# A change to a kernel

A Trainium2 kernel in raw Bass. Each change is traced through the code before it is run; then its result is given, and at the end why.

## The inputs

From the reference program:

~~~python
kernel_name = 'mk_flamingo_gated_d4_seqx_r4_7c7bfb'
~~~

The reference program's inputs, by name, type and shape:

~~~text
x: float32 [4, 512, 256]
ctx_1024: float32 [4, 1024, 256]
mask_BxSxS2_bf1: bool [4, 512, 1024]
g_xattn: float32 [4]
g_ffn: float32 [4]
L0_xattn_wq: float32 [256, 256]
L0_xattn_bq: float32 [256]
L0_xattn_wk: float32 [256, 256]
L0_xattn_bk: float32 [256]
L0_xattn_wv: float32 [256, 256]
L0_xattn_bv: float32 [256]
L0_xattn_wo: float32 [256, 256]
L0_xattn_bo: float32 [256]
L0_ffn_w1: float32 [1024, 256]
L0_ffn_b1: float32 [1024]
L0_ffn_w2: float32 [256, 1024]
L0_ffn_b2: float32 [256]
L1_xattn_Wq: float32 [16, 256, 16]
L1_xattn_bq: float32 [16, 16]
L1_xattn_Wk: float32 [16, 256, 16]
L1_xattn_bk: float32 [16, 16]
L1_xattn_Wv: float32 [16, 256, 16]
L1_xattn_bv: float32 [16, 16]
L1_xattn_Wo: float32 [256, 256]
L1_xattn_bo: float32 [256]
L1_ffn_kernel: bfloat16 [256, 256]
L1_ffn_input_scale: float32 [1]
L1_ffn_kernel_scale: float32 [1]
L1_ffn_bias: bfloat16 [256]
L2_xattn_W: float32 [256, 256]
L2_xattn_b: float32 [256]
L2_ffn_W_r: float32 [256, 256]
L2_ffn_W_k: float32 [256, 256]
L2_ffn_W_v: float32 [256, 256]
L2_ffn_mu_r: float32 [256]
L2_ffn_mu_k: float32 [256]
L3_xattn_Wq: float32 [256, 256]
L3_xattn_bq: float32 [256]
L3_xattn_Wk: float32 [256, 256]
L3_xattn_bk: float32 [256]
L3_xattn_Wv: float32 [256, 256]
L3_xattn_bv: float32 [256]
L3_xattn_Wo: float32 [256, 256]
L3_xattn_bo: float32 [256]
L3_ffn_Wqkv: float32 [6, 256, 3072]
L3_ffn_q_scale: float32 [6, 64]
L3_ffn_k_scale: float32 [6, 64]
L3_ffn_Wo: float32 [6, 1024, 256]
L3_ffn_ln_g: float32 [6, 256]
L3_ffn_ln_b: float32 [6, 256]
L3_ffn_W1: float32 [6, 256, 1364]
L3_ffn_b1: float32 [6, 1364]
L3_ffn_W2: float32 [6, 682, 256]
L3_ffn_b2: float32 [6, 256]
~~~

## The kernel

This version passes the check below. Parts that the changes do not touch are left out, as marked.

~~~python
from contextlib import ExitStack
import numpy as np
import concourse.bass as bass
from concourse import mybir
ALU = mybir.AluOpType
ACT = mybir.ActivationFunctionType
AX = mybir.AxisListType
F32 = mybir.dt.float32
F32R = mybir.dt.float32r
BF16 = mybir.dt.bfloat16
FP8 = mybir.dt.float8e4
U8 = mybir.dt.uint8
I32 = mybir.dt.int32
P = 128
B, S, S2, D = 4, 512, 1024, 256
C = D // P
H = 16
HD = D // H
QT = S // P
KT = S2 // P
G4 = H // 4
FF0 = 1024 // P
PAD = 8
ROW = PAD + S
# ... lines 25 to 32 stand in the diff
HT = -(-HID // P)
VECS = {}
_n = 0
for _name, _w in (
# ... lines 37 to 50 left out
        self.parts, self.count, self.nth, self.place, self.now = list(parts), {}, {}, {}, 0
        for i, (stage, u) in enumerate(self.parts):
# ... lines 53 to 57 left out
        for self.now, (stage, u) in enumerate(self.parts):
# ... lines 59 to 76 left out
        self.engine, self.met = engine, {}
    def wait_ge(self, sem, value):
        if self.met.get(sem.name, 0) < value:
            self.engine.wait_ge(sem, value)
            self.met[sem.name] = value
# ... lines 82 to 90 left out
UNITS = [(L, b) for L in (0, 1, 3) for b in range(B)]
# ... lines 92 to 94 left out
def first_order():
    turn = {}
    def put(t, *parts):
        turn.setdefault(t, []).extend(parts)
    for n in range(len(GROUPS)):
        u = GROUPS[n]
        if n:
            put(16 * n - 12 if n > 2 else -1, ("st", u))
    for n, (L, b) in enumerate(UNITS):
        for i in range(64):
            g, j = i // 16, i % 16
            put(64 * n + i, ("M", (L, b, g, j // QT, j % QT)))
# ... lines 107 to 114 stand in the diff
            put(t + LAG + 18, ("T", (L, b, g)))
            for i in range(QT):
                put(t + LAG + 20 + i, ("R", (L, b, g, i)))
        for k in range(KT // 2):
            put(64 * n + LAG - 9 + 4 * k if n else -1, ("va", (L, b, k)))
        put(64 * n + LAG + 73, ("wo", (L, b, 0)))
        put(64 * n + LAG + (79 if n < 5 or 8 < n < 11 else 75), ("wo", (L, b, 1)))
# ... lines 122 to 141 left out
    def middle(b):
# ... lines 143 to 145 left out
        for c, at in enumerate(((3, 4, 5, 6), (7, 8, 9, 10))):
# ... lines 147 to 150 left out
        tiles = [(b, qt) for qt in range(QT)]
        out += steps("s2", tiles, (29, 33, 37, 41)) + steps("s3", tiles, (30, 34, 38, 42))
        out += steps("t2", tiles, (32, 36, 40, 44)) + steps("v2", tiles, (35, 39, 43, 45))
        out += norm_at("f2", (46, 48, 50, 51)) + [(52, [("mw", b)]), (53, [("mx", b)])]
# ... lines 155 to 161 stand in the diff
            6: middle(0), 7: middle(1), 8: middle(2), 9: middle(3), 10: spread(last_norm(0)), 11: spread(last_norm(1))}
    put(64 * 5 + 40, ("wl", "L2_ff"), ("wl", "L2_att"))
    for i in range(4):
        put(64 * 5 + 50 + i, ("qw", i))
    put(-3, ("wl", "L0_att"))
    turns = [(-3, x) for _, x in project(0, 0)]
    turns.insert(next(i for i, (t, x) in enumerate(turns) if ("pk", (0, 0, 2)) in x) + 1, (-3, [("st", GROUPS[0]), ("xi", 0), ("wl", "L0_o"), ("wl", "L0_ff")]))
# ... lines 169 to 179 left out
    for t, x in turns:
        put(t, *x)
    return Order(p for t in sorted(turn) for p in turn[t])
def first_part(nc, a, at, s):
    tensor, vector, scalar, gpsimd, sync = nc.tensor, nc.vector, nc.scalar, nc.gpsimd, nc.sync
    PE, V, A, G, SP = at.PE, at.V, at.A, at.G, at.SP
    X, gates, vec, sm, psum, tokens = at.X, at.gates, at.vec, at.sm, at.psum, at.tokens
# ... lines 187 to 194 stand in the diff
    at.over = S_["cp_dve"]
    parts_out = [s(f"parts_out{i}") for i in range(3)]
    stack_in = [s(f"stack_in{i}") for i in range(3)]
    shift_in = [s(f"shift_in{i}") for i in range(4)]
    kept = [s(f"kept{b}") for b in range(B)]
    mask_in = [s(f"mask_in{i}") for i in range(2)]
    step = at.step
    with ExitStack() as p1:
# ... lines 203 to 209 stand in the diff
        bias_b = psb("bias_b", [P, C], BF16)
# ... lines 211 to 223 stand in the diff
        sums = psb("sums", [P, S])
        stat2 = psb("stat2", [P, 4])
# ... lines 226 to 233 stand in the diff
        eo = arena[:, 1536:3584].rearrange("p (c n) -> p c n", c=C)
        ex = arena[:, 3584:4608].rearrange("p (c n) -> p c n", c=C)
        ctok = arena[:, 4608:6656].rearrange("p (t n) -> p t n", t=KT)
        pr2 = arena[:, 6656:7680].rearrange("p (k n) -> p k n", k=2)
# ... lines 238 to 241 left out
        qwork = [arena[:, 4608 + i * S:4608 + (i + 1) * S] for i in range(4)]
        xq = arena[:, 6656:7424].bitcast(BF16).rearrange("p (c n) -> p c n", c=3)
        yq = arena[:, 7680:8192].bitcast(BF16)
        magnitudes = hidden
        ff_slot = lambda i: w_ff[:, i * S:(i + 1) * S]
        sign_at = lambda i: {0: 2, 2: 2, 1: 3, 3: 3, 4: 5, 5: 6, 6: 5, 7: 6}[i]
# ... lines 248 to 257 stand in the diff
        PAIRED = {"M": "M_dve", "E": "E_act", "s2": "s2_act", "t2": "t2_act"}
        def leaves(p, table):
            return [(p, table[p[0]])] if p[0] in table else []
        def takes(p, table):
            return [p] if p[0] in table else []
        def work_opens(p):
            stage, u = p
            names = {"ln0": [("ln", u, 0)], "ln1": [("ln", u, 1)], "pj": [("f", u)], "r2": [("sg", u)]}
# ... lines 266 to 272 stand in the diff
                   lambda p: takes(p, CLOSES) + ([("acc", p[1][:3])] if p[0] == "PV" and p[1][3] == 0 else []),
                   lambda p: leaves(p, CLOSES) + ([(("acc", p[1]), "T_act")] if p[0] == "T" else []))
        two = plan(order, (0, 2, 4), lambda p: takes(p, PAIRED), lambda p: leaves(p, PAIRED))
        works = plan(order, range(3), work_opens, work_closes)
        def bank(key):
            return psum[:, one[key][0], :]
        def pair(key):
            return psum[:, two[key][0]:two[key][0] + 2, :]
        def buf(key):
            return work[:, works[key][0], :]
# ... lines 283 to 286 left out
        at_ = order.at
        norms = [u for stage, u in order.parts if stage == "ln1"]
        def norm_left(L, b):
            if L in (0, 1, 3):
                return "pj_pe", "pj", (L, b, 3)
            return {"f0": ("f0a_pe", "f0a", (b, FF0 - 1)), "f1": ("q1_dve", "q1", (b, 1)), "x2": ("ep_pe", "ep", (b, 1, 2)),
                    "f2": ("mx_dve", "mx", b), "n": ("cp_dve", "cp", b)}[L]
        def x_after(L, b):
            return {0: None, "f0": ("wo_dve", "wo", (0, b, 1)), 1: ("f0b_dve", "f0b", (b, 1)), "f1": ("wo_dve", "wo", (1, b, 1)),
                    "x2": ("m1_dve", "m1", (b, 1)), "f2": ("v2_dve", "v2", (b, QT - 1)), 3: ("r3_dve", "r3", (b, 1)),
# ... lines 297 to 304 stand in the diff
            for stage, u in order.walk():
                if stage == "ln1":
                    PE.wait_ge(S_["ln0_pool"], at_("ln0", u))
                    left(one, ("ln1", u), PE)
                    tensor.matmul(bank(("ln1", u)), ones_mean[:, :], buf(("ln", u, 0)), start=True, stop=True).then_inc(S_["ln1_pe"], 1)
                elif stage == "ln2":
                    PE.wait_ge(S_["ln1_pool"], at_("ln1", u))
                    left(one, ("ln2", u), PE)
                    for tt in range(QT):
                        ins = tensor.matmul(bank(("ln2", u))[:, tt:tt + 1], buf(("ln", u, 0))[:, tt * P:(tt + 1) * P], ones_mean[:, 0:1],
                                            start=True, stop=True)
                    ins.then_inc(S_["ln2_pe"], 1)
                elif stage == "ln3":
                    PE.wait_ge(S_["ln2_pool"], at_("ln2", u))
# ... lines 319 to 323 left out
                    ins.then_inc(S_["ln3_pe"], 1)
                elif stage == "pj":
                    L, b, j = u
                    kind, m, n = JOBS[j]
                    PE.wait_ge(S_["ln3_dve"], at_("ln3", (L, b)))
# ... lines 329 to 334 left out
                        ins = tensor.matmul(bank(("pj", u)), w[:, c, m * P:(m + 1) * P], src[c], start=c == 0, stop=c == C - 1)
                    ins.then_inc(S_["pj_pe"], 1)
                elif stage == "va":
                    L, b, k2 = u
                    left(one, ("va", u), PE)
                    for k in range(2):
                        kt = 2 * k2 + k
                        for c in range(C):
                            ins = tensor.matmul(bank(("va", u))[:, k * D:(k + 1) * D], cx[:, c, kt * P:(kt + 1) * P], wv[:, c, :],
                                                start=c == 0, stop=c == C - 1)
                    ins.then_inc(S_["va_pe"], 1)
                elif stage == "M":
                    L, b, g, h, qt = u
                    n = group_of[L, b, g]
                    PE.wait_ge(stack_in[n % 3], STACK_DMAS * (n // 3 + 1))
# ... lines 350 to 379 stand in the diff
                    L, b, g, kt = u
                    PE.wait_ge(S_["va_dve"], at_("va", (L, b, kt // 2)))
                    PE.wait_ge(S_["E_act"], at_("E", (L, b, g, kt, 1)))
                    acc = ("acc", (L, b, g))
                    if kt == 0:
                        left(one, acc, PE)
                    for h in range(4):
                        pr = probs[:, tile_of((L, b, g, kt, h // 2)) % 6, h % 2, :]
                        ins = tensor.matmul(bank(acc)[32 * h:32 * h + 32, :], values[:, kt, 4 * g + h, :], pr,
                                            start=kt == 0, stop=kt == KT - 1)
                    ins.then_inc(S_["PV_pe"], 1)
                elif stage == "wo":
                    L, b, m = u
                    PE.wait_ge(S_["wo_in"], 16 * (1 + (0, 1, 3).index(L)))
# ... lines 394 to 400 stand in the diff
                    left(one, ("bP", u), PE)
                    n = D if u == 2 else S
                    chunks = [magnitudes[:, i, j * n:(j + 1) * n] for i in MEANS[u] for j in range(S // n)]
                    for i, part in enumerate(chunks):
                        ins = tensor.matmul(bank(("bP", u))[:, 0:n], ones_mean[:, :], part, start=i == 0, stop=i == len(chunks) - 1)
                    ins.then_inc(S_["bP_pe"], 1)
                elif stage == "f0a":
                    b, i = u
                    PE.wait_ge(S_["bS_pool"], 8)
                    PE.wait_ge(S_["ln3_dve"], at_("ln3", ("f0", b)))
# ... lines 411 to 439 left out
                elif stage == "s2":
                    b, qt = u
# ... lines 442 to 455 left out
                elif stage == "v2":
                    b, qt = u
# ... lines 458 to 511 left out
        def vector_program():
# ... lines 513 to 516 left out
            for stage, u in order.walk():
                if stage == "ln1":
# ... lines 519 to 521 left out
                    if i:
                        sem, st, w = norm_left(*norms[i - 1])
# ... lines 524 to 529 left out
                    vector.tensor_scalar(ln_stats[:, 0, :], bank(("ln2", u))[:, 0:QT], EPS, None, ALU.add).then_inc(S_["ln2_dve"], 1)
                elif stage == "ln3":
# ... lines 532 to 534 left out
                    ins.then_inc(S_["ln3_dve"], 1)
                elif stage == "va":
                    L, b, k2 = u
                    n = unit_of[L, b]
                    if n:
                        V.wait_ge(S_["PV_pe"], at_("PV", UNITS[n - 1] + (3, 2 * k2 + 1)))
                    V.wait_ge(S_["va_pe"], at_("va", u))
# ... lines 542 to 545 left out
                    ins.then_inc(S_["va_dve"], 1)
                elif stage == "mc":
# ... lines 548 to 550 left out
                    if b and i < 4:
                        V.wait_ge(S_["M_dve"], at_("M", (1, b - 1, 3, 3, i)))
                    elif b:
                        V.wait_ge(S_["E_pe"], at_("E", (1, b - 1, 3, 2 * (i - 4) + 1, 1)))
                    dst = masks_q if i < 4 else masks_k
                    vector.tensor_scalar(dst[:, i % 4 * S2:(i % 4 + 1) * S2], mask_u8[:, j % 2, :], -1.0, -MASKED,
                                         ALU.add, ALU.mult).then_inc(S_["mc_dve"], 1)
                elif stage == "M":
                    L, b, g, h, qt = u
                    n = group_of[L, b, g]
# ... lines 561 to 579 stand in the diff
                    step.join()
                    step(vector.tensor_tensor(mx[:, 32:48], mx[:, 16:32], mx[:, 16:32], ALU.subtract))
                    step.join()
                    vector.tensor_tensor(mx[:, 0:16], mx[:, 0:16], mx[:, 32:48], ALU.add).then_inc(S_["sha_dve"], 1)
# ... lines 584 to 595 stand in the diff
                    V.wait_ge(S_["T_act"], at_("T", u))
                    if group_of[u]:
                        V.wait_ge(S_["T_pool"], group_of[u])
                    step(vector.stream_shuffle(sums[:, :], outs[:, g, :], [16 + i % 16 for i in range(32)]))
                elif stage == "R":
# ... lines 601 to 605 left out
                    if i == QT - 1:
                        ins.then_inc(S_["R_dve"], 1)
                elif stage == "wo":
                    L, b, m = u
                    V.wait_ge(S_["wo_act"], at_("wo", u))
                    vector.tensor_tensor(tokens(b, m), tokens(b, m), added[:, :], ALU.add).then_inc(S_["wo_dve"], 1)
# ... lines 612 to 655 left out
                elif stage == "s2":
                    b, qt = u
# ... lines 658 to 666 left out
                elif stage == "v2":
                    b, qt = u
# ... lines 669 to 681 left out
                elif stage == "mx":
                    b = u
                    step.join()
                    for i, mu in enumerate(("mu_r", "mu_k")):
                        for c in range(C):
                            dst = mixed[:, 2 * i + c, :]
# ... lines 688 to 714 left out
                elif stage == "cp":
                    b = u
                    V.wait_ge(kept[b], 16 * C)
                    V.wait_ge(S_["ln3_dve"], at_("ln3", ("n", b)))
# ... lines 719 to 721 left out
        def scalar_program():
            for stage, u in order.walk():
                if stage == "ln1":
                    A.wait_ge(S_["ln1_dve"], at_("ln1", u))
# ... lines 726 to 728 left out
                    ins.then_inc(S_["ln1_act"], 1)
                elif stage == "pj":
                    L, b, j = u
                    kind, m, n = JOBS[j]
                    i = at_("pj", u) - 1
                    bias, scale = (sm(f"L{L}_bq4", m), 0.25) if kind == "q" else (vec(f"L{L}_bk", m), 1.0)
                    A.wait_ge(S_["pj_pe"], at_("pj", u))
                    left(works, ("f", u), A)
                    f = buf(("f", u))
                    scalar.activation(f, bank(("pj", u)), ACT.Identity, bias=bias, scale=scale).then_inc(S_["pj_f"], 1)
                    A.wait_ge(S_["pj_f"], at_("pj", u))
# ... lines 740 to 749 stand in the diff
                    if i > 5:
                        A.wait_ge(S_["PV_pe"], (i - 6) // 2 + 1)
                    scalar.activation(probs[:, i % 6, :, :], pair(("E", u)), ACT.Exp).then_inc(S_["E_act"], 1)
                elif stage == "T":
                    L, b, g = u
                    n = group_of[u]
                    A.wait_ge(S_["PV_pe"], at_("PV", (L, b, g, KT - 1)))
                    if n > 3:
                        A.wait_ge(S_["wo_pe"], at_("wo", UNITS[n // 4 - 1] + (1,)))
                    scalar.activation(outs[:, g, :], bank(("acc", (L, b, g))), ACT.Copy).then_inc(S_["T_act"], 1)
                elif stage == "wo":
                    L, b, m = u
                    A.wait_ge(S_["wo_pe"], at_("wo", u))
                    added_left(A)
                    scalar.activation(added[:, :], bank(("wo", u)), ACT.Identity, bias=sm(f"L{L}_gbo", m),
                                      scale=gates[:, L:L + 1]).then_inc(S_["wo_act"], 1)
                elif stage == "bA":
                    A.wait_ge(S_["ff_in"], 16)
                    scalar.activation(magnitudes[:, u, :], ff_slot(u), ACT.Abs).then_inc(S_["bA_act"], 1)
                elif stage == "bP":
                    n, extra = (D, D / (FF0 * P)) if u == 2 else (S, 1.0)
                    A.wait_ge(S_["bP_pe"], at_("bP", u))
                    scalar.activation(magnitudes[:, MEANS[u][0], 0:n], bank(("bP", u))[:, 0:n], ACT.Copy, scale=extra).then_inc(S_["bP_act"], 1)
                elif stage == "bS":
                    if at_("bS", u) > 1:
                        A.wait_ge(S_["bS_pool"], at_("bS", u) - 1)
# ... lines 776 to 788 left out
                elif stage == "ep":
# ... lines 790 to 794 left out
                    dst = ex[:, m, :] if n == 2 else eo[:, m, n * S:(n + 1) * S]
                    scalar.activation(dst, bank(("ep", u)), ACT.Identity, bias=vec("L2_b", m)).then_inc(S_["ep_act"], 1)
                elif stage == "s2":
                    b, qt = u
                    A.wait_ge(S_["s2_dve"], at_("s2", u))
                    if qt:
                        A.wait_ge(S_["t2_pe"], at_("t2", (b, qt - 1)))
                    scalar.activation(pr2, pair(("s2", u)), ACT.Exp, bias=stat2[:, 0:1], accum_out=stat2[:, 1:2]).then_inc(S_["s2_act"], 1)
                elif stage == "t2":
                    b, qt = u
                    A.wait_ge(S_["t2_pe"], at_("t2", u))
                    if qt:
                        A.wait_ge(S_["v2_pe"], at_("v2", (b, qt - 1)))
                    scalar.activation(pt2, pair(("t2", u)), ACT.Copy).then_inc(S_["t2_act"], 1)
# ... lines 809 to 812 left out
                elif stage == "r2":
                    A.wait_ge(S_["r2_dve"], at_("r2", u))
                    scalar.activation(buf(("sg", u)), buf(("sg", u)), ACT.Exp, scale=-1.0).then_inc(S_["r2_act"], 1)
        def added_left(waits):
            i = order.now
            for st, u in reversed(order.parts[:i]):
# ... lines 819 to 824 stand in the diff
            for stage, u in order.walk():
                if stage == "ln0":
                    L, b = u
                    if x_after(L, b):
                        sem, st, w = x_after(L, b)
                        G.wait_ge(S_[sem], at_(st, w))
                    elif b:
                        G.wait_ge(S_["xs_in"], 16 * C * (B - 1))
                    else:
                        G.wait_ge(at.x_in, 16 * C)
                    left(works, ("ln", u, 0), G)
                    gpsimd.tensor_tensor(buf(("ln", u, 0)), tokens(b, 0), tokens(b, 1), ALU.add).then_inc(S_["ln0_pool"], 1)
                elif stage == "ln1":
                    G.wait_ge(S_["ln1_act"], at_("ln1", u))
                    sq = [buf(("ln", u, c)) for c in range(C)]
                    gpsimd.tensor_tensor(sq[0], sq[0], sq[1], ALU.add).then_inc(S_["ln1_pool"], 1)
                elif stage == "bS":
# ... lines 842 to 845 left out
                    G.wait_ge(S_["bP_act"], at_("bP", k))
                    G.wait_ge(S_["bS_act"], at_("bS", u))
                    pool_step(gpsimd.tensor_tensor(sg, sg, mean, ALU.mult))
                    pool_step.join()
                    pool_step(gpsimd.tensor_tensor(sg, sg, w, ALU.subtract))
                    pool_step.join()
                    gpsimd.tensor_tensor(w, w, sg, ALU.add).then_inc(S_["bS_pool"], 1)
                elif stage == "ln2":
                    G.wait_ge(S_["ln2_dve"], at_("ln2", u))
                    gpsimd.tensor_tensor(ln_stats[:, 1, :], ln_stats[:, 0, :], minus_half[:, :], ALU.pow).then_inc(S_["ln2_pool"], 1)
                if stage == "pj":
# ... lines 857 to 868 stand in the diff
                    G.wait_ge(S_["R_dve"], n + 1)
                    gpsimd.tensor_tensor(outs[:, g, :], outs[:, g, :], sums[:, :], ALU.mult).then_inc(S_["T_pool"], 1)
        def sync_program():
            for stage, u in order.walk():
                if stage == "wl":
                    if u in ("L0_att", "L1_att", "L3_att"):
                        L = int(u[1])
                        if L:
                            done = (0, 3) if L == 1 else (1, 3)
                            SP.wait_ge(S_["pj_pe"], at_("pj", done + (5,)))
                            SP.wait_ge(S_["va_pe"], at_("va", done + (3,)))
                            SP.wait_ge(S_["va_dve"], at_("va", done + (3,)))
                        sync.dma_start(w_att[:, 0:6 * D], a[u][:, 0:6 * D]).then_inc(S_["att_in"], 16)
# ... lines 882 to 890 stand in the diff
                        sync.dma_start(w_ffb[:, :, :], a["L1f_w"]).then_inc(S_["k8_in"], 16)
                    elif u == "L2_ff":
                        SP.wait_ge(S_["f0b_pe"], 2 * B)
# ... lines 894 to 896 left out
                elif stage == "xi":
                    for b in range(1, B):
                        for c in range(C):
                            sync.dma_start(X[:, c, b, PAD:ROW], a["xT"][c * P:(c + 1) * P, b, :]).then_inc(S_["xs_in"], 16)
                elif stage == "cx":
                    b, n = u[1], unit_of[u]
                    if n:
                        SP.wait_ge(S_["va_pe"], at_("va", UNITS[n - 1] + (3,)))
                    for c in range(C):
                        sync.dma_start(cx[:, c, :], a["ctxT"][c * P:(c + 1) * P, b, :]).then_inc(S_["cx_in"], 16)
                elif stage == "pk":
                    L, b, j = u
# ... lines 909 to 916 stand in the diff
                    for j in range(3 * (g // 2), 3 * (g // 2) + 3):
                        i = at_("pj", (L, b, j)) - 1
# ... lines 919 to 938 stand in the diff
                    if j > 1:
                        SP.wait_ge(S_["mc_dve"], j - 1)
                    if i < 4:
                        src, dst = a["mask"][b, i * P:(i + 1) * P, :], mask_u8[:, j % 2, :]
                    else:
                        src = a["maskT"][b, 2 * (i - 4) * P:(2 * (i - 4) + 2) * P, :].rearrange("(t p) q -> p t q", p=P)
                        dst = mask_u8[:, j % 2, :].rearrange("p (t q) -> p t q", t=2)
                    sync.dma_start(dst, src).then_inc(mask_in[j % 2], 16)
                elif stage == "xl":
                    b = u
                    if b:
                        SP.wait_ge(S_["v2_pe"], at_("v2", (b - 1, QT - 1)))
                    SP.wait_ge(S_["q1_dve"], at_("q1", (b, 1)))
                    SP.wait_ge(S_["m1_dve"], at_("m1", (b, 1)))
                    for c in range(C):
                        sync.dma_start(cx2[:, c, :], a["ctxT"][c * P:(c + 1) * P, b, :]).then_inc(S_["cx2_in"], 16)
                elif stage == "xt":
                    b = u
                    if b:
                        SP.wait_ge(S_["v2_pe"], at_("v2", (b - 1, QT - 1)))
                    SP.wait_ge(S_["q1_dve"], at_("q1", (b, 1)))
                    sync.dma_start(ctok, a["ctx"][b].rearrange("(t p) n -> p t n", p=P)).then_inc(S_["ctok_in"], 16)
                elif stage == "kp":
                    b = u
                    SP.wait_ge(S_["wo_dve"], at_("wo", (3, b, 1)))
# ... lines 964 to 973 left out
STAGED = 512
# ... lines 975 to 977 left out
def last_order():
    turn = {}
    def put(t, *parts):
        turn.setdefault(t, []).extend(parts)
# ... lines 982 to 998 left out
        for stage, lag in (("qkv", 0), ("rot", 1), ("tr", 3), ("sc", 4), ("ex", 4), ("pt", 5), ("pv", 6), ("ot", 7)):
# ... lines 1000 to 1022 left out
def last_part(nc, a, at, s):
    tensor, vector, scalar, gpsimd, sync = nc.tensor, nc.vector, nc.scalar, nc.gpsimd, nc.sync
    PE, V, A, G, SP = at.PE, at.V, at.A, at.G, at.SP
# ... lines 1026 to 1028 left out
    S_ = {name: s(name) for name in (
        "xs_act xs_pool lq_dve lq_pool rt_dve qk_pe qkv_pe sq_act qkv_act qkv_dve rot_dve rot_pool tr_pe tr_act sc_pe sc_dve ex_act "
        "pt_pe pt_act pv_pe pv_dve ot_pe ot_act ot_dve add_pe add_dve fo_pool fa_pe fa_dve fa_act fa_pool fb_pe fb_dve fb_pool fy_pe fy_dve fc_act fc_dve "
        "fgate_pe fh_pe fh_act fg_dve fi_dve fg_pool fw_pe fx_dve band_in rt_in zeroed fin_dve kept_in written").split()}
    staged_in = [s(f"staged_in{i}") for i in range(2)]
    step = at.step
    with ExitStack() as p2:
        def psb(name, shape, dt=F32):
            return p2.enter_context(nc.sbuf_tensor(name, shape, dt))
# ... lines 1038 to 1071 left out
        one = plan(order, (2, 3, 4, 5, 6, 7), banks_taken, banks_left)
        two = plan(order, (0,), lambda p: [p[1]] if p[0] == "sc" else [], lambda p: [(p[1], "ex_act")] if p[0] == "ex" else [])
# ... lines 1074 to 1099 left out
        at_ = order.at
# ... lines 1101 to 1104 left out
        def bank(key):
            return psum[:, one[key][0], :]
        def buf(*key):
            return work[:, work_at[key][0], :]
# ... lines 1109 to 1112 left out
        def chunk(u):
            kind, j = u[0], u[-1]
            if kind == "f":
                to = [w[:, j * STAGED:(j + 1) * STAGED] for w in (w12_hi, w12_lo)]
                return a["w12"][u[1]][:, j * STAGED:(j + 1) * STAGED], to
            src = a["quads"][u[1], u[3]]
            if kind == "q":
                to = [w[:, wqkv_at[u[1:4]][0], j * STAGED:(j + 1) * STAGED] for w in (wqkv_hi, wqkv_lo)]
                return src[:, j * STAGED:(j + 1) * STAGED], to
            return src[:, QW:QW + 2 * D], [w[:, wout_at[u[1:4]][0], :] for w in (wout_hi, wout_lo)]
        def three(ps, wh, wl, xh, xl, first, last, moving_weights=False):
# ... lines 1124 to 1127 left out
        def rows(i):
# ... lines 1129 to 1146 left out
        def tensor_program():
            PE.wait_ge(S_["band_in"], 16)
            PE.wait_ge(S_["zeroed"], 1)
            for stage, u in order.walk():
                if stage == "qkv":
# ... lines 1152 to 1155 left out
                    qk, vp, wh, wl = bank(("qkv", u, 0)), bank(("qkv", u, 1)), wqkv_hi[:, wqkv_at[w][0], :], wqkv_lo[:, wqkv_at[w][0], :]
# ... lines 1157 to 1170 left out
                elif stage == "sc":
# ... lines 1172 to 1175 left out
                    for w in range(2):
                        for e in range(2):
                            half = slice(64 * e, 64 * e + 64)
# ... lines 1179 to 1211 left out
                elif stage == "wo":
# ... lines 1213 to 1216 left out
                    wh, wl = wout_hi[:, wout_at[w][0], :], wout_lo[:, wout_at[w][0], :]
# ... lines 1218 to 1263 left out
        def vector_program():
# ... lines 1265 to 1268 left out
            for stage, u in order.walk():
# ... lines 1270 to 1307 left out
                elif stage == "sc":
                    st, y = soft(u), stat("norm", u)[:, 8:12]
# ... lines 1310 to 1315 left out
                    by_half = lambda x: x.rearrange("p (j e) -> p e j", e=2)
                    vector.scalar_tensor_tensor(out=by_half(st[:, 4:8]), in0=top, scalar=-1.0,
                                                in1=by_half(y), op0=ALU.mult, op1=ALU.mult).then_inc(S_["sc_dve"], 1)
                elif stage == "pv":
                    ps = bank(("pv", u, 0))[:, 0:4 * (LHD + 1)].rearrange("p (h d) -> p h d", h=4)
# ... lines 1321 to 1337 left out
                        ins = vector.tensor_tensor(tokens(b, m), bank(("wo", u, m)), tokens(b, m), ALU.add)
# ... lines 1339 to 1386 left out
        def scalar_program():
            for stage, u in order.walk():
# ... lines 1389 to 1413 left out
                elif stage == "tr":
                    tt, n, ps = u[3], key_at["kT", u[:3]][0], bank(("tr", u, 0))
# ... lines 1416 to 1426 left out
                elif stage == "ex":
                    st, y, pr = soft(u), stat("norm", u)[:, 8:12], probs[:, prob_at["p", u][0], :, :]
# ... lines 1429 to 1469 left out
        def gpsimd_program():
            pool_step = at.pool_step
            G.wait_ge(S_["zeroed"], 1)
            for stage, u in order.walk():
# ... lines 1474 to 1483 left out
                elif stage == "rot":
                    t1, t2, st = buf("t1", u), buf("t2", u), stat("norm", u)
# ... lines 1486 to 1542 left out
def build(nc, a, out):
    ctx = ExitStack()
    with ctx:
# ... lines 1546 to 1550 left out
        at = Shared()
        at.PE, at.V, at.A, at.G, at.SP = (Waiting(e) for e in (tensor, vector, scalar, gpsimd, sync))
        PE, V, A, G, SP = at.PE, at.V, at.A, at.G, at.SP
        at.vector_step, at.pool_step = s("vector_step"), Steps(at.G, s("pool_step"))
        psum = ctx.enter_context(nc.psum_tensor("psum", [P, 8, 512], F32))
        X = sb("x_resid", [P, C, B, ROW])
# ... lines 1557 to 1588 left out
        for L, gi in (("L0", 0), ("L1", 1), ("L3", 3)):
# ... lines 1590 to 1600 left out
        at.X, at.gates, at.vec, at.sm, at.psum, at.tokens, at.step = X, gates, vec, sm, psum, tokens, step
        at.ident, at.ident_b, at.ones_mean, at.x_in, at.x_kept, at.out = ident, ident_b, ones_mean, x_in, x_kept, out
# ... lines 1603 to 1609 left out
def lay_out(i):
# ... lines 1611 to 1640 left out
    for L in ("L0", "L1", "L3"):
# ... lines 1642 to 1647 left out
        cols[f"b1g{d}"][:, HT - 1] = np.roll(cols[f"b1g{d}"][:, HT - 1], P // 2)
        cols[f"b2{d}"] = col(i["L3_ffn_b2"][d])
    a["vecs"] = np.zeros((P, N_VECS), np.float32)
    for name, at in VECS.items():
# ... lines 1652 to 1658 stand in the diff
    freqs = t[:, None] * (1.0 / 10000.0 ** (half / LHD)).astype(np.float32)[None]
    power = (t - n // 2) / (WIN // 2)
    scale = ((half + 0.4 * LHD) / (1.4 * LHD)).astype(np.float32)[None] ** power[:, None]
    cos, sin = np.cos(freqs), np.sin(freqs)
    tab = np.zeros((2, n, 2, LHD), np.float32)
    for j, f in enumerate((8.0 * scale, 1.0 / scale)):
# ... lines 1665 to 1669 left out
    rows = [np.concatenate([own, np.full((WIN, WIN), MASKED)], 1), np.concatenate([own, prev], 1)]
# ... lines 1671 to 1675 left out
    wo = i["L3_ffn_Wo"].reshape(DEPTH, 4, 4 * LHD, D)
# ... lines 1677 to 1697 left out
~~~

## The check

Each version is built for the chip and then run in the instruction-level simulator with its race detector on. The run must end, and the outputs must be finite and agree with the reference within bounds. A version can fail by a data race, a semaphore race, a deadlock, NaN or inf, wrong values, a read of memory that it has not written, or a refusal by the build. The simulator fills memory that was never written with NaN and refuses most reads of bytes that still belong to an earlier tile.

## Change 1, to the kernel above

~~~diff
--- before.py
+++ after.py
@@ -25,8 +25,9 @@
 EPS = 1e-5
 MASKED = -1e30
 PIECE = S // 4
-PAIRS = [(0, 0), (0, 1), (0, 2), (1, 0), (1, 1), (2, 0)]
+PAIRS = [(0, 0), (0, 1), (1, 0)]
 STACK = len(PAIRS) * HD
+HALF_ROWS = P // 2
 DEPTH, LHD, WIN = 6, 64, 64
 INNER = H * LHD
 HID = int(D * 4 * 2 / 3)
@@ -107,8 +108,7 @@
             put(64 * n + i + LAG, ("E", (L, b, g, j // 2, j % 2)))
         for g in range(G4):
             t = 64 * n + 16 * g
-            if L == 1:
-                put(t + 16, ("sha", (L, b, g)))
+            put(t + 16, ("sha", (L, b, g)))
             put(t + 17, ("sh", (L, b, g)))
             for kt in range(KT):
                 put(t + LAG + 2 * kt + 3, ("PV", (L, b, g, kt)))
@@ -155,7 +155,7 @@
         out += steps("k2", [(b, m) for m in range(C)], (55, 56)) + steps("r2", [(b, m) for m in range(C)], (57, 58))
         out += steps("rr", [(b, m, i) for m in range(C) for i in range(2)], (60, 61, 62, 63)) + steps("r3", [(b, m) for m in range(C)], (61, 63))
         return sorted(out, key=lambda x: x[0])
-    loads = {2: [("wl", "L1_o")], 6: [("wl", "L3_o")]}
+    loads = {4: [("wl", "L1_o")], 8: [("wl", "L3_o")]}
     signs = [[("bA", 0), ("bA", 2)], [("bA", 1), ("bA", 3)], [("bP", 0)], [("bA", 4), ("bA", 5)], [("bP", 1)], [("bA", 6), ("bA", 7)], [], [("bP", 2)]]
     signs += [x for i in (0, 2, 1, 3, 4, 5, 6, 7) for x in ([], [("bS", i)])]
     fill = {0: spread(signs), 2: forward0(0), 3: forward0(1), 4: forward0(2), 5: forward0(3),
@@ -187,8 +187,8 @@
     ident, ident_b, ones_mean = at.ident, at.ident_b, at.ones_mean
     order = first_order()
     S_ = {name: s(name) for name in (
-        "ln0_pool ln1_pe ln1_dve ln1_act ln1_pool ln2_pe ln2_dve ln2_pool ln3_pe ln3_dve half_set pj_pe pj_f pj_act pj_pool pk_act pk_pool va_pe va_dve mc_dve M_pe M_dve sha_dve "
-        "sh_pe sh_dve E_pe E_act PV_pe T_act R_dve T_pool wo_pe wo_act wo_dve bA_act bP_pe bP_act bS_act bS_pool xs_in "
+        "ln0_pool ln1_pe ln1_dve ln1_act ln1_pool ln2_pe ln2_dve ln2_pool ln3_pe ln3_dve half_set pj_pe pj_f pj_act pj_pool va_pe va_dve mc_dve M_pe M_dve sha_dve "
+        "sh_pe sh_dve ones_set E_pe E_act PV_pe T_act R_dve T_pool wo_pe wo_act wo_dve bA_act bP_pe bP_act bS_act bS_pool xs_in "
         "f0a_pe f0a_act f0b_pe f0b_act f0b_dve qw_dve q1_dve m1_pe m1_dve ep_pe ep_act s2_pe s2_dve s2_act s3_dve t2_pe t2_act "
         "v2_pe v2_dve mx_dve k2_pe k2_dve k2_act r2_pe r2_dve r2_act r3_pe r3_dve cp_dve "
         "att_in wo_in ff_in l2ff_in l2att_in k8_in bias_in cx_in cx2_in ctok_in").split()}
@@ -203,7 +203,7 @@
         def psb(name, shape, dt=F32):
             return p1.enter_context(nc.sbuf_tensor(name, shape, dt))
         w_att = psb("w_att", [P, 7 * D])
-        w_o = psb("w_o", [P, 2, G4 * D])
+        w_o = psb("w_o", [P, G4 * D])
         arena = psb("arena", [P, 8704])
         l2_att = psb("l2_att", [P, 2 * D])
         w_ffb = psb("w_ffb", [P, C, D], BF16)
@@ -211,13 +211,13 @@
         cx = psb("ctx", [P, C, S2])
         xn = psb("xn", [P, C, ROW])
         work = psb("work", [P, 3, S])
-        parts = psb("parts", [P, 3, 3, S], BF16)
-        stacks = [psb(f"stack{i}", [P, 3 * S2]) for i in range(3)]
+        parts = psb("parts", [P, 3, 2, S], F32R)
+        stacks = [psb(f"stack{i}", [P, 3 * S2], F32R) for i in range(3)]
         values = psb("values", [P, KT, H, 32])
         probs = psb("probs", [P, 6, 2, S])
         outs = psb("attn", [P, G4, S])
         maxes = psb("maxes", [P, 4, 48])
-        shifts = psb("shifts", [16, 4, 2, P], BF16)
+        shifts = psb("shifts", [16, 4, 2, P], F32R)
         masks_q = psb("mask_by_query", [P, QT * S2], BF16)
         masks_k = psb("mask_by_key", [P, KT * S], BF16)
         mask_u8 = psb("mask_u8", [P, 2, S2], U8)
@@ -226,8 +226,8 @@
         ln_stats = psb("ln_stats1", [P, 2, QT])
         minus_half = psb("minus_half1", [P, QT])
         added = psb("added", [P, S])
-        q_dram = {u: nc.dram_tensor(f"q_parts{u[0]}{u[1]}", [D, 3, S], BF16).ap() for u in UNITS}
-        k_dram = {u: nc.dram_tensor(f"k_parts{u[0]}{u[1]}", [D, 3, S2], BF16).ap() for u in UNITS}
+        q_dram = {u: nc.dram_tensor(f"q_parts{u[0]}{u[1]}", [D, 2, S], F32).ap() for u in UNITS}
+        k_dram = {u: nc.dram_tensor(f"k_parts{u[0]}{u[1]}", [D, 2, S2], F32).ap() for u in UNITS}
         w_ff = arena[:, 0:4096]
         hidden = arena[:, 4096:8192].rearrange("p (k n) -> p k n", k=FF0)
         w3 = arena[:, 0:6 * D].rearrange("p (w c n) -> p w c n", w=3, c=C)
@@ -248,10 +248,10 @@
         w1 = w_ff[:, 0:FF0 * D].rearrange("p (c n) -> p c n", c=C)
         w2 = w_ff[:, FF0 * D:2 * FF0 * D].rearrange("p (k n) -> p k n", k=FF0)
         wq, wk, wv = (w_att[:, i * 2 * D:(i + 1) * 2 * D].rearrange("p (c n) -> p c n", c=C) for i in range(3))
-        wo = {L: w_o[:, i, :].rearrange("p (g n) -> p g n", g=G4) for L, i in ((0, 0), (1, 1), (3, 0))}
+        wo = w_o[:, :].rearrange("p (g n) -> p g n", g=G4)
         wt = l2_att[:, :].rearrange("p (c n) -> p c n", c=C)
-        kst = [st[:, 0:2 * S2].bitcast(BF16).rearrange("p (h n) -> p h n", h=4) for st in stacks]
-        qst = [st[:, 2 * S2:3 * S2].bitcast(BF16).rearrange("p (h n) -> p h n", h=4) for st in stacks]
+        kst = [st[:, 0:2 * S2].rearrange("p (j n) -> p j n", j=2) for st in stacks]
+        qst = [st[:, 2 * S2:3 * S2].rearrange("p (j n) -> p j n", j=2) for st in stacks]
         CLOSES = {"ln1": "ln1_dve", "ln2": "ln2_dve", "ln3": "ln3_dve", "pj": "pj_f", "va": "va_dve", "sh": "sh_dve", "wo": "wo_act", "bP": "bP_act",
                   "f0a": "f0a_act", "f0b": "f0b_act", "m1": "m1_dve", "ep": "ep_act", "v2": "v2_dve", "k2": "k2_dve", "r2": "r2_dve",
                   "r3": "r3_dve"}
@@ -266,7 +266,7 @@
             return names.get(stage, [])
         def work_closes(p):
             stage, u = p
-            names = {"ln2": [(("ln", u, i), "ln2_pe") for i in range(2)], "pk": [(("f", u), "pk_pool")],
+            names = {"ln2": [(("ln", u, i), "ln2_pe") for i in range(2)], "pj": [(("f", u), "pj_pool")],
                      "r3": [(("sg", u), "r3_dve")]}
             return names.get(stage, [])
         one = plan(order, (6, 7),
@@ -297,8 +297,12 @@
                     "n": ("wo_dve", "wo", (3, b, 1))}[L]
         group_of = {u: n for n, u in enumerate(GROUPS)}
         unit_of = {u: n for n, u in enumerate(UNITS)}
-        STACK_DMAS = 16 * (2 * len(PAIRS) + 1)
+        STACK_DMAS = 16 * 4 * len(PAIRS)
         tile_of = lambda u: at_("E", u) - 1
+        def head_rows(e, n):
+            return slice(e * HALF_ROWS, e * HALF_ROWS + n)
+        def max_at(h, qt):
+            return h % 2 * 8 + h // 2 * QT + qt
         def ctx_tokens(n, of=cx):
             return [of[:, c, n * S:(n + 1) * S] for c in range(C)]
         def tensor_program():
@@ -350,30 +354,29 @@
                     left(two, ("M", u), PE)
                     ps, q, k = pair(("M", u)), qst[n % 3], kst[n % 3]
                     for i in range(2):
-                        ins = tensor.matmul(ps[:, i, :], q[0:STACK, h, qt * P:(qt + 1) * P], k[0:STACK, h, i * S:(i + 1) * S],
+                        e, j, half = (h % 2, h // 2, i) if L == 1 else (i, h // 2, h % 2)
+                        on = head_rows(e, STACK)
+                        ins = tensor.matmul(ps[:, i, :], q[on, j, qt * P:(qt + 1) * P], k[on, j, half * S:(half + 1) * S],
                                             start=True, stop=True)
                     ins.then_inc(S_["M_pe"], 1)
                 elif stage == "sh":
                     n = group_of[u]
-                    if u[0] == 1:
-                        PE.wait_ge(S_["sha_dve"], at_("sha", u))
-                    else:
-                        PE.wait_ge(S_["M_dve"], at_("M", u + (3, 3)))
+                    PE.wait_ge(S_["sha_dve"], at_("sha", u))
                     left(one, ("sh", u), PE)
                     tensor.transpose(bank(("sh", u))[0:16, 0:P], maxes[:, n % 4, 0:16], ident[:, :]).then_inc(S_["sh_pe"], 1)
                 elif stage == "E":
                     L, b, g, kt, p = u
                     n = group_of[L, b, g]
-                    PE.wait_ge(shift_in[n % 4], 32 * (n // 4 + 1))
+                    PE.wait_ge(shift_in[n % 4], 64 * (n // 4 + 1))
                     if L == 1:
                         PE.wait_ge(S_["mc_dve"], at_("mc", (b, 4 + kt // 2)))
                     left(two, ("E", u), PE)
                     ps, q, ky = pair(("E", u)), qst[n % 3], kst[n % 3]
                     for i in range(2):
-                        h = 2 * p + i
-                        ins = tensor.matmul(ps[:, i, :], ky[0:STACK + 2, h, kt * P:(kt + 1) * P], q[0:STACK + 2, h, :],
-                                            start=True, stop=L != 1)
-                        if L == 1:
+                        on = head_rows(i, STACK + 2)
+                        ins = tensor.matmul(ps[:, i, :], ky[on, p, kt * P:(kt + 1) * P], q[on, p, :], start=True, stop=L != 1)
+                    if L == 1:
+                        for i in range(2):
                             ins = tensor.matmul(ps[:, i, :], ident_b[:, :], masks_k[:, kt * S:(kt + 1) * S], start=False, stop=True)
                     ins.then_inc(S_["E_pe"], 1)
                 elif stage == "PV":
@@ -394,7 +397,7 @@
                     PE.wait_ge(S_["T_pool"], at_("R", (L, b, 3, 3)) // QT)
                     left(one, ("wo", u), PE)
                     for g in range(G4):
-                        ins = tensor.matmul(bank(("wo", u)), wo[L][:, g, m * P:(m + 1) * P], outs[:, g, :], start=g == 0, stop=g == G4 - 1)
+                        ins = tensor.matmul(bank(("wo", u)), wo[:, g, m * P:(m + 1) * P], outs[:, g, :], start=g == 0, stop=g == G4 - 1)
                     ins.then_inc(S_["wo_pe"], 1)
                 elif stage == "bP":
                     PE.wait_ge(S_["bA_act"], max(at_("bA", i) for i in MEANS[u]))
@@ -561,19 +564,22 @@
                     V.wait_ge(S_["M_pe"], at_("M", u))
                     if n > 3:
                         V.wait_ge(S_["sh_pe"], at_("sh", GROUPS[n - 4]))
-                    i = h * QT + qt
-                    to = maxes[:, n % 4, i:i + 1]
                     if L == 1:
+                        to = maxes[:, n % 4, max_at(h, qt):max_at(h, qt) + 1]
                         V.wait_ge(S_["mc_dve"], at_("mc", (b, qt)))
                         scores = pair(("M", u)).rearrange("p i n -> p (i n)")
                         ins = vector.tensor_tensor_reduce(out=scores, in0=scores, in1=masks_q[:, qt * S2:(qt + 1) * S2], scale=1.0,
                                                           scalar=-3e38, op0=ALU.add, op1=ALU.max, accum_out=to)
                     else:
-                        ins = vector.tensor_reduce(to, pair(("M", u)), AX.XY, ALU.max)
+                        at0 = h % 2 * 16 + h // 2 * QT + qt
+                        ins = vector.tensor_reduce(maxes[:, n % 4, at0:at0 + 9:8], pair(("M", u)), AX.X, ALU.max)
                     ins.then_inc(S_["M_dve"], 1)
                 elif stage == "sha":
                     mx = maxes[:, group_of[u] % 4, :]
                     V.wait_ge(S_["M_dve"], at_("M", u + (3, 3)))
+                    if u[0] != 1:
+                        vector.tensor_tensor(mx[:, 0:16], mx[:, 0:16], mx[:, 16:32], ALU.max).then_inc(S_["sha_dve"], 1)
+                        continue
                     step(vector.tensor_scalar(mx[:, 16:32], mx[:, 0:16], 0.5 * MASKED, None, ALU.is_gt))
                     step.join()
                     step(vector.reciprocal(mx[:, 16:32], mx[:, 16:32]))
@@ -584,12 +590,12 @@
                 elif stage == "sh":
                     n = group_of[u]
                     if n > 3:
-                        V.wait_ge(shift_in[n % 4], 32 * (n // 4))
+                        V.wait_ge(shift_in[n % 4], 64 * (n // 4))
                     V.wait_ge(S_["sh_pe"], at_("sh", u))
                     ps = bank(("sh", u))[0:16, 0:P]
                     step(vector.tensor_scalar(shifts[:, n % 4, 0, :], ps, -1.0, None, ALU.mult))
                     step.join()
-                    vector.scalar_tensor_tensor(out=shifts[:, n % 4, 1, :], in0=ps, scalar=-1.0, in1=shifts[:, n % 4, 0, :],
+                    vector.scalar_tensor_tensor(out=shifts[:, n % 4, 1, :], in0=ps, scalar=-1.0, in1=shifts[:, n % 4, 0, :].bitcast(F32),
                                                 op0=ALU.mult, op1=ALU.subtract).then_inc(S_["sh_dve"], 1)
                 elif stage == "T":
                     L, b, g = u
@@ -740,10 +746,6 @@
                     if i > 2:
                         A.wait_ge(parts_out[i % 3], 16 * (i // 3))
                     scalar.activation(parts[:, i % 3, 0, :], f, ACT.Copy).then_inc(S_["pj_act"], 1)
-                elif stage == "pk":
-                    i = at_("pj", u) - 1
-                    A.wait_ge(S_["pj_pool"], at_("pj", u))
-                    scalar.activation(parts[:, i % 3, 1, :], buf(("f", u)), ACT.Copy).then_inc(S_["pk_act"], 1)
                 elif stage == "E":
                     i = tile_of(u)
                     A.wait_ge(S_["E_pe"], at_("E", u))
@@ -819,6 +821,10 @@
                 if st in ("wo", "f0b"):
                     waits.wait_ge(S_[st + "_dve"], at_(st, u))
                     break
+        def set_ones(n):
+            for e in range(2):
+                ins = gpsimd.memset(kst[n][e * HALF_ROWS + 32:(e + 1) * HALF_ROWS, :, :].bitcast(F32), 1.0)
+            ins.then_inc(S_["ones_set"], 1)
         def gpsimd_program():
             pool_step = at.pool_step
             G.wait_ge(S_["half_set"], 1)
@@ -857,12 +863,10 @@
                     i = at_("pj", u) - 1
                     f = buf(("f", u))
                     G.wait_ge(S_["pj_act"], at_("pj", u))
-                    gpsimd.tensor_tensor(f, f, parts[:, i % 3, 0, :], ALU.subtract).then_inc(S_["pj_pool"], 1)
-                elif stage == "pk":
-                    i = at_("pj", u) - 1
-                    G.wait_ge(S_["pk_act"], at_("pk", u))
-                    gpsimd.tensor_tensor(parts[:, i % 3, 2, :], buf(("f", u)), parts[:, i % 3, 1, :],
-                                         ALU.subtract).then_inc(S_["pk_pool"], 1)
+                    gpsimd.tensor_tensor(parts[:, i % 3, 1, :], f, parts[:, i % 3, 0, :].bitcast(F32),
+                                         ALU.subtract).then_inc(S_["pj_pool"], 1)
+                elif stage == "st" and group_of[u] < len(stacks):
+                    set_ones(group_of[u])
                 elif stage == "R" and u[3] == QT - 1:
                     L, b, g, i = u
                     n = group_of[L, b, g]
@@ -882,9 +886,9 @@
                         sync.dma_start(w_att[:, 6 * D:7 * D], a["bv"][:, (0, 1, None, 2)[L], :]).then_inc(S_["att_in"], 16)
                     elif u in ("L0_o", "L1_o", "L3_o"):
                         L = int(u[1])
-                        if L == 3:
-                            SP.wait_ge(S_["wo_pe"], at_("wo", (0, 3, 1)))
-                        sync.dma_start(w_o[:, int(L == 1), :], a[f"L{L}_att"][:, 6 * D:10 * D]).then_inc(S_["wo_in"], 16)
+                        if L:
+                            SP.wait_ge(S_["wo_pe"], at_("wo", ((0, 3, 1) if L == 1 else (1, 3, 1))))
+                        sync.dma_start(w_o[:, :], a[f"L{L}_att"][:, 6 * D:10 * D]).then_inc(S_["wo_in"], 16)
                     elif u == "L0_ff":
                         sync.dma_start(w_ff, a[u]).then_inc(S_["ff_in"], 16)
                         sync.dma_start(bias_b[:, :], a["L1f_bias"]).then_inc(S_["bias_in"], 16)
@@ -909,8 +913,8 @@
                     kind, m, n = JOBS[j]
                     i = at_("pj", u) - 1
                     dram = (q_dram if kind == "q" else k_dram)[L, b]
-                    SP.wait_ge(S_["pk_pool"], at_("pk", u))
-                    sync.dma_start(dram[m * P:(m + 1) * P, :, n * S:(n + 1) * S], parts[:, i % 3, :, :]).then_inc(parts_out[i % 3], 16)
+                    SP.wait_ge(S_["pj_pool"], at_("pj", u))
+                    sync.dma_start(dram[m * P:(m + 1) * P, :, n * S:(n + 1) * S], parts[:, i % 3, :, :].bitcast(F32)).then_inc(parts_out[i % 3], 16)
                 elif stage == "st":
                     L, b, g = u
                     n = group_of[u]
@@ -919,20 +923,24 @@
                         SP.wait_ge(parts_out[i % 3], 16 * (i // 3 + 1))
                     if n > 2:
                         SP.wait_ge(S_["E_pe"], at_("E", GROUPS[n - 3] + (KT - 1, 1)))
+                    if n < len(stacks):
+                        SP.wait_ge(S_["ones_set"], at_("st", u))
                     k, q = kst[n % 3], qst[n % 3]
                     rows = slice(g * 4 * HD, (g + 1) * 4 * HD)
-                    for i, (pq, pk) in enumerate(PAIRS):
-                        sync.dma_start(q[i * HD:(i + 1) * HD, :, :], q_dram[L, b][rows, pq, :].rearrange(
-                            "(h d) n -> d h n", d=HD)).then_inc(stack_in[n % 3], 16)
-                        sync.dma_start(k[i * HD:(i + 1) * HD, :, :], k_dram[L, b][rows, pk, :].rearrange(
-                            "(h d) n -> d h n", d=HD)).then_inc(stack_in[n % 3], 16)
-                    sync.dma_start(k[STACK:STACK + 2, :, :], a["ones"].rearrange("r (h n) -> r h n", h=4)).then_inc(stack_in[n % 3], 16)
+                    by_half = lambda x: x.rearrange("(j e d) n -> e d j n", e=2, d=HD)
+                    for e in range(2):
+                        for i, (pq, pk) in enumerate(PAIRS):
+                            on = slice(e * HALF_ROWS + i * HD, e * HALF_ROWS + (i + 1) * HD)
+                            sync.dma_start(q[on, :, :].bitcast(F32), by_half(q_dram[L, b][rows, pq, :])[e]).then_inc(stack_in[n % 3], 16)
+                            sync.dma_start(k[on, :, :].bitcast(F32), by_half(k_dram[L, b][rows, pk, :])[e]).then_inc(stack_in[n % 3], 16)
                 elif stage == "sh":
                     n = group_of[u]
                     SP.wait_ge(S_["sh_dve"], at_("sh", u))
-                    for i in range(2):
-                        dst = qst[n % 3][STACK + i:STACK + i + 1, :, :].rearrange("r h (t q) -> r (h t) q", q=P)
-                        sync.dma_start(dst, shifts[:, n % 4, i, :]).then_inc(shift_in[n % 4], 16)
+                    for e in range(2):
+                        for i in range(2):
+                            r = e * HALF_ROWS + STACK + i
+                            dst = qst[n % 3][r:r + 1, :, :].rearrange("r j (t q) -> r (j t) q", q=P)
+                            sync.dma_start(dst.bitcast(F32), shifts[8 * e:8 * e + 8, n % 4, i, :].bitcast(F32)).then_inc(shift_in[n % 4], 16)
                 elif stage == "ml":
                     b, i = u
                     j = at_("ml", u) - 1
@@ -1652,7 +1660,6 @@
         a["vecs"][:, at:at + cols[name].shape[1]] = cols[name]
     a["ident"] = np.eye(P, dtype=np.float32)
     bf16 = i["L1_ffn_kernel"].dtype
-    a["ones"] = np.ones((2, 4 * S2), bf16)
     n, h = S, LHD // 2
     half = np.arange(0, LHD, 2, dtype=np.float32)
     t = np.arange(n, dtype=np.float32)
~~~

### Trace

1. Hunks in order.
- `PAIRS` 6 to 3 entries, `STACK` 96 to 48, `HALF_ROWS` = 64.
- `sha` is scheduled for every layer.
- `L1_o` and `L3_o` loads move to units 4 and 8.
- `pk_act` and `pk_pool` go, `ones_set` comes.
- `w_o` is single; `parts`, `stacks`, `shifts` become F32R; DRAM parts become F32 `[D, 2, n]`.
- `kst`/`qst` are `[P, 2, n]`; work buffer `f` closes on `pj_pool`.
- `STACK_DMAS` 208 to 192; `head_rows`, `max_at` are new.
- PE `M` and `E` read rows 0.. or 64..; `shift_in` counts 64; mask matmuls follow both score matmuls.
- Vector `M` and `sha` use new columns of `maxes`.
- Scalar and Pool `pk` go; `set_ones` memsets on Pool.
- Sync: `w_o` waits, `pk` waits `pj_pool`, 12 stack DMAs, 4 shift DMAs; `a["ones"]` goes.

2. Counts. `st` issues 2 halves × 3 pairs × 2 = 12 DMAs, 192 = `16 * 4 * 3`. PE waits 192, 192, 192, 384 for n = 0..3, and 192·16 for n = 47. `sh` issues 4 DMAs, 64; PE waits 64 at n = 0 and 128 at n = 4, Vector waits 64 at n = 4. The counts agree with the increments.

3. Row layout. `by_half` splits 64 rows as `(j e d)`, so head h = 2j + e. Half e holds partitions 64e + 0..47, shifts 64e + 48 and 64e + 49. `E` uses i = e, p = j, head 2p + i, which `PV` reads as `tile_of(.., h // 2)`, `h % 2`. The products hi·hi, hi·lo, lo·hi cover the score up to lo·lo.

4. Columns of `maxes`. For L == 1, `max_at` gives e·8 + j·4 + qt. For other layers, part (h, qt) holds head e = i in bank i, key half h % 2. `at0` = 0 for (0,0) writes columns 0 and 8; h = 1, qt = 0 writes 16 and 24; h = 3, qt = 3 gives 23 and 31. All 32 columns are written, and `max(mx[0:16], mx[16:32])` joins the key halves under the wait on `M_dve` for (3, 3). After the transpose, `shifts[8e:8e+8]` lands on `(j t)`. Reuse of columns 16:32 at n + 4 sits behind `sh_pe` of n, which follows `sha_dve`. The mapping is consistent. The `continue` skips only the L == 1 steps, and PE's old `M_dve` wait is carried by `sha`.

5. `set_ones`. Are ones rows written before reads, and do the memsets race the DMAs? They cover partitions 32..63 and 96..127; K DMAs overwrite 32..47 and 96..111 after `SP.wait_ge(ones_set, at_("st", u))`, values 1, 2, 3. Only the e = 1 memset increments. Does that cover e = 0? The Trainium skill, GPSIMD Engine Reference, states per-core service of each instruction and completion only when all eight cores are done, but core k starts the next instruction after its own share, and completion of writes is judged per instruction. A strict detector could treat the first memset as uncovered; in queue order it retires before the second. This stays a possible race, not a certain one. PE reads rows 48, 49 behind `stack_in`, whose DMAs follow `ones_set`.

6. `pj` chain. ACT writes `parts[i%3, 0]` after `parts_out`; Pool waits `pj_act`, then writes `parts[i%3, 1]`; sync waits `pj_pool`. The earlier DMA out of slot i % 3 is covered through ACT's wait. The removed waits (`pj_pool` on ACT, `pk_act` on Pool) guarded only the third part. `f` is released by `pj_pool`, its last reader. Closed by `G.wait_ge(S_["pj_act"], ...)`.

7. `w_o`. `L1_o` waits `wo_pe` of (0,3,1), scheduled at turn 192 + LAG + 79, inside unit 4. If the load sits early in unit 4, sync blocks until PE reaches that part. Does PE need later sync work first? `E` of group 16 at turn 256 + LAG needs `sh` of group 16, put at turn 256 + 17 on sync, and precedes `wo` (0,3,1) at 271 + LAG. If the load precedes turn 273 in order, sync waits on PE and PE waits on sync. The turn of `loads[4]` inside the unit is set in lines left out. The old `L3_o` at unit 6 waited on unit 3 and gives no evidence for unit 4. Open.

8. Space. `w_o` −4096 B, `parts` 9216 to 12288 (+3072), `stacks` unchanged at 12288 each, `shifts` 2048 to 4096 (+2048): net +1024 B per partition. The total cannot be formed.

9. PSUM row tiles. `M` for layers other than 1 and `E` write row tiles 0 and 64 to different banks `ps[:, 0]`, `ps[:, 1]` within a part. Across parts, for L == 1 too, consecutive parts use other pairs, released by `left(two, ...)`. In `E` for L == 1, the mask matmul for i = 0 has K = 128 and writes bank 0 after the 50-row tile at rows 0..63, and the one for i = 1 writes bank 1 after the tile at rows 64..127, with no semaphore between. The Trainium skill, PSUM — Partial Sum Buffer, states that different row tiles of one tiling mode must not write one bank at once without software synchronisation; these two belong to different tiling modes, which the page does not measure. Before the change K was 98, a full-array tile. A bank conflict is possible here. The same holds for banks reused, but those pass through reader semaphores.

10. F32R legality. The matmul operands `q`, `k` are float32r views of `stacks`. Their writers are `sync.dma_start(q[on].bitcast(F32), ...)` and the same for `k`, the shift DMAs through `dst.bitcast(F32)`, and `memset(...bitcast(F32), 1.0)`. The Trainium skill, DMA: Bandwidth & Descriptors, states that a float32r destination always casts and only GpSimd may issue that; the bitcast makes these plain F32 copies, legal on SP. The bytes read as float32r are then produced under dtype F32, never by an instruction with float32r output in that tensor. Whether the build demands a rounded producer, the Trainium skill does not say. Start partitions 0 and 64 match row tile positions; the Pool write with F32R output and F32 inputs is likewise undocumented.

11. Values. hi is `f` rounded to F32R, lo is the rounded remainder; the dropped lo·lo term is of second order in the rounding step. The shift pair reconstructs −max the same way, and softmax is insensitive to its small error.

12. Weighing. Counts, layout and buffer reuse close. No fault is certain from printed lines. Met first would be a build refusal over float32r operands written as F32 (step 10); the sync/PE cycle (step 7) and the bank or memset race (steps 9, 5) could only show in the run. The riskiest new access the lines decide is the K DMA over memset rows 32..47, closed by `SP.wait_ge(S_["ones_set"], at_("st", u))`. The forecast is a narrow pass.

Verdict before the run: it passes the check (chance of passing: 50 in 100).

### Result

The version failed with a data race.

~~~text
RaceCondition: Serialization hazard (Pool instruction with Q7 core 2 writing SBUF partitions 32-47 then Pool instruction with Q7 core 0 writing SBUF partitions 32-47): the earlier instruction is Pool instruction #12 and engine Pool is only synchronized with Pool instructions through #9 when the current instruction issues; two Q7 cores both reading, or both writing, the same 16 SBUF partitions at the same time can corrupt data and hang the Pool engine (seen on trn2 hardware). Make the Pool engine wait for the earlier instruction's completion before it issues the current one.
Earlier instruction:
I-15453 :  PL TensorTensor wait:S[pj_act]>=4 out=[dt.float32r@parts_set+512:[[3072, 128], [1, 512]]] in=[dt.float32@work_set+1024:[[1536, 128], [1, 512]], dt.float32@parts_set:[[3072, 128], [1, 512]]] op=AluOpType.subtract  update:S[pj_pool]++1
Current instruction:
I-15454 :  PL Memset out=[dt.float32@stack0_set+98304:[[3072, 32], [1, 2048]]] mode=Const constant=1065353216 
~~~

## Trying a fix

The earlier instruction, I-15453, is the fourth `pj` subtraction on Pool (`pj_act` >= 4). It starts at partition 0, so core 2 writes partitions 32-47. The current one, I-15454, is the first memset of `set_ones(0)`: offset 98304 / 3072 = partition 32. Cores are counted from the operand's start, so its core 0 writes 32-47. `set_ones` waits for nothing, and Pool is synchronized only through #9, while the subtraction is #12. The added `kst[n][e * HALF_ROWS + 32:...]` slice sets this off. The memset at 96 shifts the cores likewise, and a later Pool instruction from partition 0 meets both. A repair can keep the cores on their own partitions or wait on both sides. One memset over all 128 partitions does the former; every K DMA already follows `ones_set`.

~~~diff
--- before.py
+++ after.py
@@ -823,7 +823,5 @@
                     break
         def set_ones(n):
-            for e in range(2):
-                ins = gpsimd.memset(kst[n][e * HALF_ROWS + 32:(e + 1) * HALF_ROWS, :, :].bitcast(F32), 1.0)
-            ins.then_inc(S_["ones_set"], 1)
+            gpsimd.memset(kst[n][:, :, :].bitcast(F32), 1.0).then_inc(S_["ones_set"], 1)
         def gpsimd_program():
             pool_step = at.pool_step
~~~

From start partition 0, core k of the memset serves the same 16 partitions as core k of its Pool neighbours, before and after it. The count stays one `ones_set` increment per stack, now covering every written row, and no space is added. The memset also touches rows 0-31 and 64-95, but all K DMAs into them wait for `ones_set`. Left are the `L1_o` load position, the PSUM row tiles and the space total, which the early race may have hidden; a pass is more likely than not. Chance of passing: 76 in 100.

The patched version passed the check.

The pass confirms that the Q7 race is gone and that neither the `L1_o` load position nor the space total stopped this version; no chip run was made. The early race could not have hidden the space total, because a version is built before it is run and the first version had reached its run. The patch cures the fault by matching cores, with no added wait. It gives up only the narrow write: the memset now also fills rows 0-31 and 64-95, which the K DMAs overwrite. No printed line shows another Pool operand starting off partition 0, but parts of the Pool program are left out.

## Why change 1 failed

The rule that decides the case stands in the message: two Q7 cores must not both read, or both write, the same 16 partitions at once, and it applies here although the tensors differ. The cores of a Pool compute instruction are counted from the operand's start partition. Before the change the ones came by DMA from `a["ones"]`, so this stage had no Pool instruction. The message reports corruption and hangs on trn2; no chip run is shown.

The trace in hindsight. Step 5 stood on the faulty lines but asked only about DMAs, PE and the single increment: "Does that cover e = 0?" It never paired the memset with the Pool instruction before it. The printed code showed a Pool write starting at partition 32, called with no `G.wait_ge`, and `("st", GROUPS[0])` inserted among the projection parts. The step did not ask whether the start partition changes which core writes. Its claim "in queue order it retires before the second" orders one memset against the other and says nothing of the subtract before them. Step 12 then named the wrong riskiest access.

The counts in steps 2, 4, 7 and 8 recount correctly. Step 6 is wrong on a detail that did not matter: of the removed waits, ACT's on `pj_pool` guarded the old second part, `parts[:, i % 3, 1, :]`, and only Pool's on `pk_act` guarded the third. The suspicions of steps 7, 9 and 10 concern lines the patched version keeps. It was built and ran to its end, so the refusal of step 10 and the cycle of step 7 did not occur; for the bank conflict of step 9 the pass settles nothing about the chip. The single-increment doubt disappears there, as one memset remains.

To carry over. When a change adds a GpSimd compute instruction whose operand starts at another partition than the operands of other Pool instructions, check it against those before and after it, in any tensor: if two different Q7 cores both read, or both write, the same 16 partitions and Pool has not waited for the earlier instruction's completion, the checker reports a race between Q7 cores.
